# A change to a kernel

A Trainium2 kernel in Tile. Each change is traced through the code before it is run; then its result is given, and at the end why.

## The inputs

The reference program's inputs, by name, type and shape:

~~~text
L0_attn_x: float32 [16, 256, 128]
L0_attn_W_qkv: float32 [128, 384]
L0_attn_ln_gamma: float32 [8]
L0_attn_ln_beta: float32 [8]
L0_attn_W_proj: float32 [128, 128]
L0_attn_b_proj: float32 [128]
L0_ffn_Wqkv: float32 [6, 128, 3072]
L0_ffn_q_scale: float32 [6, 64]
L0_ffn_k_scale: float32 [6, 64]
L0_ffn_Wo: float32 [6, 1024, 128]
L0_ffn_ln_g: float32 [6, 128]
L0_ffn_ln_b: float32 [6, 128]
L0_ffn_W1: float32 [6, 128, 682]
L0_ffn_b1: float32 [6, 682]
L0_ffn_W2: float32 [6, 341, 128]
L0_ffn_b2: float32 [6, 128]
~~~

## The kernel

This version passes the check below. Parts that the changes do not touch are left out, as marked.

~~~python
from contextlib import ExitStack
import numpy as np
import concourse.bass as bass
import concourse.tile as tile
from concourse import mybir
from concourse.masks import make_identity
from concourse._compat import with_exitstack
F32 = mybir.dt.float32
FR = mybir.dt.float32r
HP = mybir.dt.float16
BF = mybir.dt.bfloat16
AF = mybir.ActivationFunctionType
ALU = mybir.AluOpType
AX = mybir.AxisListType
PSUM = bass.MemoryType.PSUM
DEPTH = 6
LAYERS = 6
WB = 2
NV = 3
NK, NQ = 2, 3
LAG_S, LAG_A, LAG_W = 1, 2, 4
OFF_S, OFF_A, OFF_W, OFF_F = -0.5, 0.3, 0.5, 0.0
LOAD_AT = 9
LASTG = 1
TAIL = True
LASTA, LASTS = 1, 1
SPLIT = (3, 1, 1, 2, 1)
SPLIT0 = (2, 2, 2, 1, 1)
USE = dict(p=0, s=1, a=2, v=3, t=3, w=1, f=4)
LQ0, LH0, LS0, LO0, LN0 = 2, 4, 6, 7, 9
F0 = (0.3, 0.3, 0.6, 0.4, 0.6, 0.3)
NB = 16
NG = 4
GB = 4
H = 16
EPS = 1e-5
CHUNKS = ((0, 128), (128, 128), (256, 85))
QPRE = 2.0
KPRE = 4.0
MAXK = 16.0
MASK = 32768.0
PK = 192
VPRE = 16.0
WOPRE = 64.0
@with_exitstack
def kernel_body(
# ... lines 47 to 63 left out
    b2,
    tabs,
    selk,
    selq,
    edges,
    gk,
    out,
):
    nc = tc.nc
    V, S, G, T = nc.vector, nc.scalar, nc.gpsimd, nc.tensor
    dma = nc.sync.dma_start
    const = ctx.enter_context(tc.tile_pool(name="const", bufs=1))
    dpool = ctx.enter_context(tc.tile_pool(name="dram", bufs=1, space=bass.MemoryType.DRAM))
    ident = const.tile([128, 128], F32, name="ident")
    make_identity(nc, ident)
    onesm = const.tile([128, 128], F32, name="onesm")
    G.memset(onesm, 1.0 / 128.0)
    center = const.tile([128, 128], F32, name="center")
    V.tensor_tensor(center, ident, onesm, ALU.subtract)
    epst = const.tile([128, 1], F32, name="epst")
    G.memset(epst, EPS)
    tiny = const.tile([128, 1], F32, name="tiny")
    G.memset(tiny, 1e-36)
    gkt = const.tile([128, 1], F32, name="gkt")
    dma(gkt, gk)
    xg = [const.tile([128, GB, 257], F32, name=f"xg{g}") for g in range(NG)]
    for g in range(NG):
        G.memset(xg[g][64:128, :, 0:1], 0.0)
    r1d = [dpool.tile([128, 8, 128], F32, name=f"r1d{g}") for g in range(NG)]
    edge = const.tile([128, 144], HP, name="edge")
    dma(edge, edges)
    wpool = ctx.enter_context(tc.tile_pool(name="wpool", bufs=1))
    w2t = wpool.tile([128, 3, 128], F32, name="w2t")
    G.memset(w2t, 0.0)
    b1t = wpool.tile([128, 2, 3], F32, name="b1t")
    G.memset(b1t, 0.0)
    w1hl = wpool.tile([128, 2, 2, 384], FR, name="w1hl")
    wohl = wpool.tile([128, 2, 8, 128], HP, name="wohl")
    b2t = wpool.tile([128, 1], F32, name="b2t")
    wq = [wpool.tile([128, 2, 512], FR, name=f"wqkv{n}") for n in range(6)]
    tqs = {}
    def load_qkv(i, n):
        raw = wpool.tile([128, 512], F32, name="wraw", bufs=2)
        dma(raw, wqkv[i][:, n * 512 : n * 512 + 512])
        V.tensor_copy(wq[n][:, 0], raw)
        G.tensor_tensor(wq[n][:, 1], raw, wq[n][:, 0].bitcast(F32), ALU.subtract)
    def load_tq(i):
        tq = wpool.tile([128, 2, 2, 2, 2, 32], F32, name="tq", bufs=2)
        raw = wpool.tile([128, 512], F32, name="wraw", bufs=2)
        tab = raw.rearrange("p (s j f g d) -> p s j f g d", s=2, j=2, f=2, g=2)
        dma(tab, tabs)
        raw = wpool.tile([128, 512], F32, name="wraw", bufs=2)
        for s, src in ((0, qsc), (1, ksc)):
            rep = raw[:, s * 64 : s * 64 + 64]
            dma(rep, src[i].partition_broadcast(128))
            for pt in range(2):
                V.tensor_tensor(
                    tq[:, s, pt],
                    tab[:, s, pt],
                    rep.rearrange("p (f o d) -> p f o d", f=2, o=1).to_broadcast([128, 2, 2, 32]),
                    ALU.mult,
                )
        tqs[i] = tq
    def load_wo(i):
        for hb in range(2):
            rawf = wpool.tile([128, 4, 128], F32, name="wraw", bufs=2)
            dma(rawf, wo[i][:, hb * 4 : hb * 4 + 4])
            S.activation(wohl[:, 0, hb * 4 : hb * 4 + 4], rawf, AF.Copy, scale=WOPRE)
            V.scalar_tensor_tensor(
                wohl[:, 1, hb * 4 : hb * 4 + 4], rawf, WOPRE, wohl[:, 0, hb * 4 : hb * 4 + 4], ALU.mult, ALU.subtract
            )
    def column(dst, src):
        dma(dst, src.rearrange("(f o) -> f o", o=1))
    def load_w1(i, bank):
        gb = wpool.tile([128, 2], F32, name="gb", bufs=1)
        column(gb[:, 0:1], lng[i])
        column(gb[:, 1:2], lnb[i])
        for t in range(2):
            raw = wpool.tile([128, 512], F32, name="wraw", bufs=2)
# ... lines 143 to 158 left out
    def load_w2(i):
        for n, (a, k) in enumerate(CHUNKS):
            dma(w2t[0:k, n], w2[i][a : a + k])
        column(b2t, b2[i])
    S.preload_act_table_set("natural_log_exp_and_others")
    def merge(parts):
        todo = []
        for off, n, gen in parts:
            for c in range(n):
                todo.append(((c + off) / n, len(todo), gen))
        for _, _, gen in sorted(todo, key=lambda e: e[:2]):
            next(gen, None)
    def first_attention(p1, p2, p3, pqp, psp0, pop, pyp, ptp=None):
        ptp = ptp or pyp
        def rsqrt(dst, src, scale):
# ... lines 174 to 178 left out
            a = p3.tile([128, n], F32, name=f"rqa{n}")
            b = p3.tile([128, n], F32, name=f"rqb{n}")
# ... lines 181 to 187 left out
        def row_stats(xt, pre):
            mu = p3.tile([128, 4], F32, name=f"{pre}mu")
            rs = p3.tile([128, 4], F32, name=f"{pre}rs")
            sq = p3.tile([128, 128], F32, name="sq0")
            for t in range(4):
                S.activation(sq, xt[:, t], AF.Copy, scale=-1.0 / 128.0, accum_out=mu[:, t : t + 1])
            for t in range(4):
                S.activation(sq, xt[:, t], AF.Square, bias=mu[:, t : t + 1], accum_out=rs[:, t : t + 1])
            rsqrt(rs, rs, 1.0 / 128.0)
            return mu, rs
        U = {}
        class Unit:
            pass
        def load_x(u):
            e = U[u] = Unit()
            e.xt = p3.tile([128, 4, 128], F32, name="xt", bufs=5)
            dma(e.xt, x_in[2 * u : 2 * u + 2].rearrange("b (j t) c -> t (b j) c", j=2))
        w0r = p1.tile([128, 384], F32, name="w0r", bufs=1)
        load_x(0)
        dma(w0r, w0)
        wp = p3.tile([128, 2, 128], F32, name="wp", bufs=1)
        for c in range(2):
            dma(wp[c * 64 : c * 64 + 64], wp0)
        gam = p1.tile([128, 8], F32, name="gam", bufs=1)
        bet = p1.tile([128, 8], F32, name="bet", bufs=1)
        bpt = p3.tile([128, 128], F32, name="bpt", bufs=1)
# ... lines 214 to 216 left out
        pm = pqp.tile([128, 512], F32, name="pq")
# ... lines 218 to 220 left out
        wm = p1.tile([128, 32], F32, name="wm", bufs=1)
# ... lines 222 to 224 left out
        w0hl = p1.tile([128, 2, 384], FR, name="w0hl", bufs=1)
# ... lines 226 to 228 left out
        v0 = [p3.tile([128, 2, 8, 18], HP, name=f"v0_{t}", bufs=1) for t in range(NV0)]
# ... lines 230 to 232 left out
        def stage_load(u):
# ... lines 234 to 237 left out
            e.rv = p1.tile([128, 4], F32, name="rv")
            V.tensor_scalar(e.rv, e.rs, VPRE, None, ALU.mult)
            yield
            e.xnt = p1.tile([128, 2, 4, 128], FR, name="xnt")
            pt = ptp.tile([128, 4, 128], F32, name="pt" if ptp is not pyp else "py")
# ... lines 243 to 248 left out
        def stage_qkv(u):
            e = U[u]
            e.qk = p1.tile([128, 4, 256], F32, name="qk")
            for t in range(4):
                pq = pqp.tile([128, 512], F32, name="pq")
# ... lines 254 to 263 left out
            sq = p1.tile([128, 128, 8], F32, name="sqk")
            S.activation(sq, qk3, AF.Square)
            sm = p1.tile([128, 128], F32, name="sm")
# ... lines 267 to 272 left out
        def stage_heads(u):
            e = U[u]
            e.hl = []
            for s in range(2):
                src = e.qk[:, :, s * 128 : s * 128 + 128].rearrange("p t (h d) -> p t h d", d=8)
                hl = p1.tile([128, 4, 16, 4, 8], HP, name=f"hl{s}")
# ... lines 279 to 286 left out
                tr = p2.tile([128, 4, 4, 128], HP, name=f"tr{s}")
# ... lines 288 to 292 left out
        def stage_soft(u, n2):
            e = U[u]
            p0 = p2.tile([128, 2, 8, 128], F32, name="p0")
            for n in range(2):
                t = 2 * n2 + n
                for jj in range(2):
                    ps = psp0.tile([128, 4, 2, 64], F32, name="ps")
# ... lines 300 to 311 left out
                    nm = p2.tile([128, 8], F32, name="nm0", bufs=4)
# ... lines 313 to 322 left out
            for n in range(2):
                pf = p0[:, n]
                S.activation(pf, pf, AF.Exp)
                ph = p2.tile([128, 2, 8, 128], HP, name="ph")
                S.copy(ph[:, 0], pf)
                G.tensor_tensor(ph[:, 1], pf, ph[:, 0], ALU.subtract)
                e.pt[n] = p3.tile([128, 16, 128], HP, name="pt0", bufs=3)
                nc.sync.dma_start_transpose(e.pt[n], ph.rearrange("p l m k -> p (l m k)"))
                yield
        def stage_out(u, n2):
            e = U[u]
            for n in range(2):
# ... lines 335 to 337 left out
                o0 = p3.tile([128, 2, 8, 8], F32, name="o0")
                for c in range(2):
                    r = slice(64 * c, 64 * c + 64)
                    po = pop.tile([128, 8, 18], F32, name="po")
# ... lines 342 to 345 left out
                    rc = p3.tile([128, 8], F32, name="rc0")
# ... lines 347 to 356 left out
                py = pyp.tile([128, 512], F32, name="py")
                T.transpose(py[:, 0:128], o0.rearrange("p c a b -> p (c a b)"), ident)
                ot0 = p3.tile([128, 128], F32, name="ot0")
                S.copy(ot0, py[:, 0:128])
                py = pyp.tile([128, 512], F32, name="py")
# ... lines 362 to 373 left out
        def stage_norm(u):
# ... lines 375 to 378 left out
            xn = p3.tile([128, 4, 128], F32, name="xn")
# ... lines 380 to 383 left out
            pt = ptp.tile([128, 4, 128], F32, name="pt" if ptp is not pyp else "py")
# ... lines 385 to 390 left out
        NU = 8
        for k in range(2 * NU + LN0):
# ... lines 393 to 407 left out
            if LAYERS and k == LOAD_AT + 7:
                load_tq(0)
                load_wo(0)
                load_w1(0, lambda: pqp.tile([128, 512], F32, name="pq"))
                load_w2(0)
    def layernorm_half(sq, dst, src, bank):
        pm = bank()
        n = src.shape[1]
        T.matmul(pm.rearrange("p (b t) -> p b t", b=n), center, src, start=True, stop=True)
        S.activation(sq, pm, AF.Square)
        pm = bank()
        T.matmul(pm, onesm, sq, start=True, stop=True)
        S.activation(sq, pm, AF.Ln, bias=epst)
        S.activation(sq, sq, AF.Exp, scale=-0.5)
        V.tensor_tensor(
            dst.rearrange("p (b t) -> p b t", b=n), src, sq.rearrange("p (b t) -> p b t", b=n), ALU.mult
        )
    with ExitStack() as st:
        fas = [st.enter_context(tc.tile_pool(name=f"fa{n}", bufs=2)) for n in range(3)]
        fps = [
            st.enter_context(tc.tile_pool(name=f"fp{n}", bufs=k, space=PSUM)) for n, k in enumerate(SPLIT0)
        ]
        first_attention(*fas, *fps)
    banks = [ctx.enter_context(tc.tile_pool(name=f"bank{n}", bufs=k, space=PSUM)) for n, k in enumerate(SPLIT)]
    def bank(kind):
        n = USE[kind]
        return banks[n].tile([128, 512], F32, name=f"bank{n}")
    front = ctx.enter_context(tc.tile_pool(name="front", bufs=WB))
    keep = ctx.enter_context(tc.tile_pool(name="keep", bufs=1))
    hold = ctx.enter_context(tc.tile_pool(name="hold", bufs=1))
    work = ctx.enter_context(tc.tile_pool(name="work", bufs=WB))
    kas = [keep.tile([128, H * 160 + 32], HP, name=f"kas{n}") for n in range(NV)]
    for n in range(NV):
        G.memset(kas[n][:, 0 : H * 160].rearrange("p (h k) -> p h k", k=160)[:, :, 128:160], 0.0)
        G.memset(kas[n][:, H * 160 :], 0.0)
    vbs = [keep.tile([128, H, 65], F32, name=f"vb{n}") for n in range(NV)]
    for n in range(NV):
        G.memset(vbs[n][:, :, 64:65], 1.0 / VPRE)
    kms = [keep.tile([128, H * PK + 32], HP, name=f"kms{n}") for n in range(NK)]
    qms = [hold.tile([128, H, 128], HP, name=f"qms{n}") for n in range(NQ)]
    for n in range(NK):
        G.memset(kms[n][:, H * PK :], 0.0)
    def fill(n):
        if n < NK:
            dma(
                kms[n][64:128, 0 : H * PK].rearrange("p (h k) -> p h k", k=PK),
                selk.unsqueeze(1).to_broadcast([64, H, PK]),
            )
        if n < NQ:
            dma(qms[n][64:128], selq.unsqueeze(1).to_broadcast([64, H, 128]))
    tiles = {}
    total = LAYERS * 32
    class Tl:
        pass
    def stage_x(t):
        i, r = divmod(t, 32)
        g, r = divmod(r, 8)
        b, j = divmod(r, 2)
        d = tiles[t] = Tl()
        d.t, d.i, d.g, d.b, d.j = t, i, g, b, j
        if j == 0:
            xhl = front.tile([128, 2, 2, 4, 32], FR, name="xhl", bufs=2)
            xb = xg[g][:, b, 0:256].rearrange("p (j w t) -> p j w t", j=2, w=4)[:, :, ::-1]
            S.copy(xhl[:, 0], xb)
            V.tensor_tensor(xhl[:, 1], xb, xhl[:, 0].bitcast(F32), ALU.subtract)
            d.xhl = xhl.rearrange("p a j s t -> p a j (s t)")
        else:
            d.xhl = tiles[t - 1].xhl
    def project(d, n):
        pp = bank("p")
        for q, (a, c) in enumerate(((0, 0), (0, 1), (1, 0))):
            T.matmul(pp, d.xhl[:, a, d.j], wq[n][:, c], start=(q == 0), stop=(q == 2))
        if d.t % 32 == 31 and d.i + 1 < LAYERS:
            load_qkv(d.i + 1, n)
        return pp
    def stage_p(t):
        d = tiles[t]
        tq = tqs[d.i]
        d.qt = front.tile([128, H, 128], HP, name="qt", bufs=3)
        d.km, d.qm = kms[t % NK], qms[t % NQ]
        d.ka = kas[t % NV]
        d.kat = d.ka[:, 0 : H * 160].rearrange("p (h k) -> p h k", k=160)
        for s in (1, 0):
            r = front.tile([128, 16], F32, name="r", bufs=3)
            mcs = []
            for hb in range(2):
                pp = project(d, 2 * s + hb)
                p4 = pp.rearrange("p (h f d) -> p h f d", f=2, d=32)
                prod = front.tile([128, 8, 2, 2, 32], F32, name="mc", bufs=2)
                V.tensor_tensor(
                    prod,
                    p4.unsqueeze(3).to_broadcast([128, 8, 2, 2, 32]),
                    tq[:, s, d.j].unsqueeze(1).to_broadcast([128, 8, 2, 2, 32]),
                    ALU.mult,
                )
                mc = front.tile([128, 8, 64], F32, name="sum", bufs=5)
                m2 = prod.rearrange("p h f g d -> p h f (g d)")
                sq = front.tile([128, 8, 64], F32, name="sq")
                S.activation(sq, pp.rearrange("p (h d) -> p h d", d=64), AF.Square)
                V.tensor_reduce(r[:, hb * 8 : hb * 8 + 8], sq, AX.X, ALU.add)
                (V if t % 2 and s and hb == 0 else G).tensor_tensor(mc, m2[:, :, 0], m2[:, :, 1], ALU.add)
                mcs.append(mc)
                if hb == 0:
                    yield
            S.activation(r, r, AF.Ln, bias=tiny)
            S.activation(r, r, AF.Exp, scale=-0.5)
            G.tensor_scalar(r, r, 1e12, None, ALU.min)
            for hb in range(2):
                mc = mcs[hb]
                rb = r[:, hb * 8 : hb * 8 + 8]
                G.tensor_tensor(mc, mc, rb.unsqueeze(2).to_broadcast([128, 8, 64]), ALU.mult)
                hl = front.tile([128, 8, 2, 64], HP, name="hl", bufs=4)
                hi, lo = hl[:, :, 1 - s], hl[:, :, s]
                S.copy(hi, mc)
                G.tensor_tensor(lo, mc, hi, ALU.subtract)
                hs = slice(hb * 8, hb * 8 + 8)
                dst = d.kat[:, hs, 0:128] if s else d.qt[:, hs]
                nc.sync.dma_start_transpose(dst, hl.rearrange("p h a d -> p (h a d)"))
            yield
        d.vb = vbs[t % NV]
        for hb in range(2):
            pp = project(d, 4 + hb)
            S.copy(d.vb[:, hb * 8 : hb * 8 + 8, 0:64], pp.rearrange("p (h d) -> p h d", d=64))
            if hb:
                if d.j:
                    p = tiles[t - 1]
                    V.tensor_scalar(d.kat[:, :, 128:160], p.kat[:, :, 0:32], gkt, None, ALU.mult)
            yield
    def spans(d, u):
        if u == 0:
            return 0, 96
        return 64, (96 if d.j else 64)
    def stage_s(t):
        d = tiles[t]
        nm = work.tile([128, 2, 8], F32, name="nm", bufs=3)
        dma(d.qm[0:64], d.qt[64:128])
        km = d.km[0:64, 0 : H * PK].rearrange("p (h k) -> p h k", k=PK)
        for u in range(2):
            dma(km[:, :, 96 * u : 96 * u + 96], d.kat[0:64, :, 64 * u : 64 * u + 96])
        kb = d.km[0:127, 0 : H * PK].rearrange("p (h w k) -> p h w k", w=6, k=32)
        for u in range(2):
            ps = bank("p" if t >= total - LASTS else "s").rearrange("p (m q) -> p m q", q=64)
            for m in range(8):
                for a in range(2):
                    for w in range(2):
                        h, r0, c0 = 2 * m + a, 64 * a + 32 * w, 64 * u + 32 * w
                        keys = kb[:, h, 3 * u + w : 3 * u + w + 2]
                        if c0 == 96 and d.j == 0:
                            keys = keys[:, 0:1].to_broadcast([127, 2, 32])
                        T.matmul(
                            ps[r0 : r0 + 32, m].rearrange("p (w k) -> p w k", w=2),
                            d.qm[0:127, h, c0 : c0 + 32],
                            keys,
                            start=True,
                            stop=True,
                        )
            V.tensor_reduce(nm[:, u], ps, AX.X, ALU.max, negate=True)
            yield
        d.va = work.tile([128, H, 65], F32, name="va", bufs=2)
        dma(d.va[0:64], d.vb[64:128])
        if d.j:
            dma(d.va[64:96], tiles[t - 1].vb[0:32])
        pm = bank("t")[0:16, 0:128]
        T.transpose(pm, nm.rearrange("p c m -> p (c m)"), ident)
        mr = work.tile([16, 2, 64], HP, name="mr", bufs=2)
        S.activation(mr, pm.rearrange("p (a q) -> p a q", a=2), AF.Copy, scale=1.0 / MAXK)
        for u in range(2):
            dma(
                d.qm[127:128].rearrange("p (m a) q -> p m a q", a=2)[:, :, :, 64 * u : 64 * u + 64],
                mr[8 * u : 8 * u + 8],
            )
        yield
    def stage_a(t):
        d = tiles[t]
        ohl = work.tile([128, 2, 2, 8, 64], HP, name="ohl", bufs=2)
        pts, ofs = {}, {}
        def scores(u, a):
            k0, rows = spans(d, u)
            if a == 0:
                pts[u] = work.tile([96, 2, 8, 64], F32, name="pt", bufs=2)
            pa = bank("p" if t >= total - LASTA else "a").rearrange("p (m q) -> p m q", q=64)
            for f in range(2):
                for m in range(8):
                    h = 2 * m + a
                    c0 = (h * PK + 96 * u, h * 160 + k0)[f]
                    w = (d.km, d.ka)[f][:, c0 : c0 + 128]
                    q = (d.qm, d.qt)[f][:, h, u * 64 : u * 64 + 64]
                    T.matmul(pa[:, m], w, q, start=(f == 0 and m == 0), stop=False)
            T.matmul(
                pa[:, :, 0:64:63],
                edge[:, 0:128],
                edge[:, 128:144].rearrange("p (m q) -> p m q", q=2),
                start=False,
                stop=True,
            )
            S.activation(pts[u][:rows, a], pa[:rows], AF.Exp)
        def values(u, mb):
            _, rows = spans(d, u)
            vv = d.va if u else d.vb
            po = bank("v")[:, 0:260].rearrange("p (m d) -> p m d", d=65)
            for m in range(4):
                for a in range(2):
                    mm = mb * 4 + m
                    T.matmul(
                        po[64 * a : 64 * a + 64, m],
                        pts[u][:rows, a, mm],
                        vv[:rows, mm * 2 + a],
                        start=True,
                        stop=True,
                    )
            rc = work.tile([128, 4], F32, name="rc", bufs=4)
            V.reciprocal(rc, po[:, :, 64])
            if mb == 0:
                ofs[u] = work.tile([128, 8, 64], F32, name="of", bufs=2)
            of = ofs[u][:, mb * 4 : mb * 4 + 4]
            V.tensor_tensor(of, po[:, :, 0:64], rc.unsqueeze(2).to_broadcast([128, 4, 64]), ALU.mult)
            if mb == 1:
                S.copy(ohl[:, 0, u], ofs[u])
                V.tensor_tensor(ohl[:, 1, u], ofs[u], ohl[:, 0, u], ALU.subtract)
        for f, *p in (
            (scores, 0, 0),
            (scores, 0, 1),
            (scores, 1, 0),
            (values, 0, 0),
            (scores, 1, 1),
            (values, 0, 1),
            (values, 1, 0),
            (values, 1, 1),
        ):
            f(*p)
            if (f, *p) == (values, 1, 1):
                d.ot = work.tile([128, 2, 2, 4, 128], HP, name="ot", bufs=2)
                nc.sync.dma_start_transpose(
                    d.ot.rearrange("p l c m q -> p (l c m) q"), ohl.rearrange("p l c m d -> p (l c m d)")
                )
            yield
    def stage_w(t):
        d = tiles[t]
        py = bank("w")
        n = 0
        for pq in range(4):
            for hp in range(2):
                for l, e in ((0, 0), (0, 1), (1, 0)):
                    T.matmul(
                        py[:, 0:128].rearrange("p (c q) -> p c q", c=2),
                        wohl[:, e, pq * 2 + hp],
                        d.ot[:, l, :, pq, hp * 64 : hp * 64 + 64],
                        start=(n == 0),
                        stop=(n == 23),
                    )
                    n += 1
        yv = py[:, 0:128].rearrange("p (s t) -> p s t", t=32)
        for a in range(2):
            r = slice(64 * a, 64 * a + 64)
            c0 = 128 * d.j + a
            xv = xg[d.g][r, d.b, c0 : c0 + 128].rearrange("p (w t) -> p w t", t=32)[:, ::-1]
            V.scalar_tensor_tensor(xv, yv[r], 1.0 / (VPRE * WOPRE), xv, ALU.mult, ALU.add)
        if t % 32 == 31 and d.i + 1 < LAYERS:
            load_wo(d.i + 1)
        yield
    def emit_out(b, nb):
        g, k = divmod(b, GB)
        n = 2 * nb
        pool, name, bufs = (front, "sum", 5) if b >= NB - 2 else (work, "of", 2)
        r1 = pool.tile([128, 4, 128], F32, name=name, bufs=bufs)[:, 0:n]
        dma(r1, r1d[g][:, 2 * k : 2 * k + n])
        pool, name, bufs = (front, "sum", 5) if b >= NB - 2 else (work, "gt", 1)
        yt = pool.tile([128, 12 if name == "gt" else 4, 128], F32, name=name, bufs=bufs)[:, 0:n]
        for a in range(2):
            r = slice(64 * a, 64 * a + 64)
            pm = bank("p")[:, 0:256].rearrange("p (t c) -> p t c", c=64)[:, 0:n]
            for t in range(n):
                c0 = t % 2 * 128 + a
                T.transpose(pm[:, t], xg[g][r, k + t // 2, c0 : c0 + 128], ident[r, r])
            V.tensor_tensor(yt[:, :, r], pm, r1[:, :, r], ALU.add)
        dma(out[b : b + nb].rearrange("b (j t) c -> t (b j) c", j=2), yt)
    def stage_f(i, b, nb):
        last = i == LAYERS - 1
        final = b + nb == NB
        w = 256 * nb
        turn = []
        def psum():
            kind = "f"
            if last and b == NB - 1:
                turn.append(0)
                kind = "asf"[len(turn) % 3]
            elif last and b >= NB - 2 * LASTG:
                kind = "p"
            return bank(kind)[:, 0:w]
        g, k = divmod(b, GB)
        if last and b == NB - 1:
            xhl = front.tile([128, 2, 512], FR, name="mc", bufs=2)[:, :, 0:w]
            xf = front.tile([128, 512], F32, name="sum", bufs=5)[:, 0:w]
        else:
            xhl = work.tile([128, 2, 512], FR, name="xnhl", bufs=1)[:, :, 0:w]
            xf = None
        gt = work.tile([128, 3, 512], F32, name="gt", bufs=1)[:, :, 0:w]
        if xf is None:
# ... lines 706 to 710 left out
        def proj(t, n):
            pm = psum()
            for q, (a, c) in enumerate(((0, 0), (0, 1), (1, 0))):
                T.matmul(pm, w1hl[:, c, t, n * 128 : n * 128 + 128], xhl[:, a], start=(q == 0), stop=(q == 2))
            return pm
# ... lines 716 to 733 left out
        pm = psum()
# ... lines 735 to 747 left out
    for t in range(total + LAG_W + 8 if LAYERS else 0):
        if t == 0:
            stage_x(0)
        fill(t)
        if t + 1 < total:
            if (t + 1) % 32 == 0:
                load_tq((t + 1) // 32)
            stage_x(t + 1)
        parts = []
        if t < total:
            parts.append((0.0, 6, stage_p(t)))
        if 0 <= t - LAG_S < total:
            parts.append((OFF_S, 3, stage_s(t - LAG_S)))
        if 0 <= t - LAG_A < total:
            parts.append((OFF_A, 8, stage_a(t - LAG_A)))
        if 0 <= t - LAG_W < total:
            parts.append((OFF_W, 1, stage_w(t - LAG_W)))
        f = t - LAG_W - 4
        if TAIL and f == total - 6:
            parts.append((OFF_F, 8, stage_f(LAYERS - 1, NB - 2, 1)))
        if TAIL and f == total - 4:
            ffn = stage_f(LAYERS - 1, NB - 1, 1)
# ... lines 770 to 777 left out
def _constants():
    f = np.float32
    half = np.arange(0, 64, 2, dtype=f)
    inv_freq = (f(1.0) / np.power(f(10000.0), (half / f(64)).astype(f))).astype(f)
    t = np.arange(256, dtype=f)
    ang = (t[:, None] * inv_freq[None, :]).astype(f)
    cos = np.cos(ang.astype(np.float64))
    sin = np.sin(ang.astype(np.float64))
    base = ((half + f(0.4 * 64)) / f(1.4 * 64)).astype(f).astype(np.float64)
    power = ((t - 128) / 16).astype(np.float64)
    scale = base[None, :] ** power[:, None]
    e = np.rint(4 * np.log2(base))
    tabs = np.zeros((128, 2, 2, 2, 2, 32), f)
    order = np.concatenate([np.arange(32 * w, 32 * w + 32) for w in (3, 2, 1, 0)])
    for pt in range(2):
        rows = pt * 128 + order
        fr = 2.0 ** (e if pt == 0 else -e)
        for s in range(2):
            m = scale[rows] * fr * QPRE if s == 0 else KPRE / (scale[rows] * fr)
            tabs[:, s, pt, 0, 0] = tabs[:, s, pt, 1, 1] = cos[rows] * m
            tabs[:, s, pt, 0, 1] = sin[rows] * m
            tabs[:, s, pt, 1, 0] = -sin[rows] * m
    gk = np.tile((2.0 ** (2 * e)).astype(f), 4)[:, None]
    r = np.arange(32)[:, None]
    kk = np.arange(32)[None, :]
    gt, lt = kk > r, kk < r
    al, no = np.ones((32, 32), bool), np.zeros((32, 32), bool)
    even = np.concatenate([gt, lt, al, gt, lt, al], 1)
    odd = np.concatenate([al, gt, lt, al, gt, lt], 1)
    both = even[0:1] & odd[31:32]
    rows = np.concatenate([even[1:31], odd[1:31], both, even[31:32], odd[0:1]])
    selk = np.zeros((64, PK), np.float16)
    selk[:63] = np.where(rows, -MASK, 0.0)
    selk[63] = MAXK
    selq = np.zeros((64, 128), np.float16)
    for w in range(4):
        for q in range(32):
            if w % 2:
                row = 62 if q == 0 else 60 if q == 31 else 29 + q
            else:
                row = 60 if q == 0 else 61 if q == 31 else q - 1
            selq[row, 32 * w + q] = MASK
    edges = np.zeros((128, 144), np.float16)
    edges[0, 95] = edges[1, 0] = -MASK
    edges[0, 128::2] = edges[1, 129::2] = MASK
    return {"tabs": tabs, "selk": selk, "selq": selq, "edges": edges, "gk": gk}
_INS = [
# ... lines 825 to 841 left out
_OUTS = [((16, 256, 128), "float32")]
def kernel(**inputs):
# ... lines 844 to 847 left out
    def add(name, a):
        a = np.ascontiguousarray(a)
        arrays[name] = a
        args.append(nc.dram_tensor(name, a.shape, mybir.dt.from_np(a.dtype), kind="ExternalInput").ap())
    for name in _INS:
        a = np.asarray(inputs[name])
        if name == "L0_attn_W_proj":
            a = a.reshape(8, 2, 8, 128).transpose(0, 2, 1, 3).reshape(64, 2, 128)
        if name == "L0_ffn_Wo":
            a = a.reshape(DEPTH, 4, 2, 2, 64, 128).transpose(0, 2, 4, 1, 3, 5).reshape(DEPTH, 128, 8, 128)
        add(f"in_{name}_dram", a)
    for name, a in _constants().items():
        add(f"const_{name}_dram", a)
    for i, (shape, dtype) in enumerate(_OUTS):
        dt = mybir.dt.from_np(np.dtype(dtype))
        args.append(nc.dram_tensor(f"out_{i}_dram", shape, dt, kind="ExternalOutput").ap())
# ... lines 864 to 869 left out
~~~

## The check

Each version is built for the chip and then run in the instruction-level simulator with its race detector on. The run must end, and the outputs must be finite and agree with the reference within bounds. A version can fail by a data race, a semaphore race, a deadlock, NaN or inf, wrong values, a read of memory that it has not written, or a refusal by the build. The simulator fills memory that was never written with NaN and refuses most reads of bytes that still belong to an earlier tile. Tile gives a tile its slot at its first write; tiles of one tag take their slots in the order in which the code first writes them, while other ready work may be reordered; a deadlock over slots is found when the kernel is built.

## Change 1, to the kernel above

~~~diff
--- before.py
+++ after.py
@@ -17,16 +17,15 @@
 LAYERS = 6
 WB = 2
 NV = 3
-NK, NQ = 2, 3
-LAG_S, LAG_A, LAG_W = 1, 2, 4
-OFF_S, OFF_A, OFF_W, OFF_F = -0.5, 0.3, 0.5, 0.0
+NSUM = 8
+LAG_T, LAG_S, LAG_V, LAG_W = 1, 1, 2, 4
+OFF_T, OFF_S, OFF_V, OFF_W, OFF_F = -1.5, 1.0, 0.3, 0.5, 0.0
 LOAD_AT = 9
 LASTG = 1
 TAIL = True
-LASTA, LASTS = 1, 1
-SPLIT = (3, 1, 1, 2, 1)
+SPLIT = (2, 1, 2, 2, 1)
 SPLIT0 = (2, 2, 2, 1, 1)
-USE = dict(p=0, s=1, a=2, v=3, t=3, w=1, f=4)
+USE = dict(p=0, t=1, s=2, v=3, w=4, f=4)
 LQ0, LH0, LS0, LO0, LN0 = 2, 4, 6, 7, 9
 F0 = (0.3, 0.3, 0.6, 0.4, 0.6, 0.3)
 NB = 16
@@ -37,9 +36,7 @@
 CHUNKS = ((0, 128), (128, 128), (256, 85))
 QPRE = 2.0
 KPRE = 4.0
-MAXK = 16.0
-MASK = 32768.0
-PK = 192
+MASK = 1e30
 VPRE = 16.0
 WOPRE = 64.0
 @with_exitstack
@@ -63,10 +60,7 @@
     w2,
     b2,
     tabs,
-    selk,
-    selq,
-    edges,
-    gk,
+    masks,
     out,
 ):
     nc = tc.nc
@@ -84,14 +78,10 @@
     G.memset(epst, EPS)
     tiny = const.tile([128, 1], F32, name="tiny")
     G.memset(tiny, 1e-36)
-    gkt = const.tile([128, 1], F32, name="gkt")
-    dma(gkt, gk)
     xg = [const.tile([128, GB, 257], F32, name=f"xg{g}") for g in range(NG)]
     for g in range(NG):
         G.memset(xg[g][64:128, :, 0:1], 0.0)
     r1d = [dpool.tile([128, 8, 128], F32, name=f"r1d{g}") for g in range(NG)]
-    edge = const.tile([128, 144], HP, name="edge")
-    dma(edge, edges)
     wpool = ctx.enter_context(tc.tile_pool(name="wpool", bufs=1))
     w2t = wpool.tile([128, 3, 128], F32, name="w2t")
     G.memset(w2t, 0.0)
@@ -434,27 +424,20 @@
         return banks[n].tile([128, 512], F32, name=f"bank{n}")
     front = ctx.enter_context(tc.tile_pool(name="front", bufs=WB))
     keep = ctx.enter_context(tc.tile_pool(name="keep", bufs=1))
-    hold = ctx.enter_context(tc.tile_pool(name="hold", bufs=1))
     work = ctx.enter_context(tc.tile_pool(name="work", bufs=WB))
-    kas = [keep.tile([128, H * 160 + 32], HP, name=f"kas{n}") for n in range(NV)]
+    identr = keep.tile([128, 128], FR, name="identr")
+    V.tensor_copy(identr, ident)
+    identb = keep.tile([128, 128], BF, name="identb")
+    V.tensor_copy(identb, ident)
+    maskf = keep.tile([128, 2, 64], F32, name="maskf")
+    dma(maskf, masks)
+    maskb = keep.tile([128, 2, 64], BF, name="maskb")
+    V.tensor_copy(maskb, maskf)
+    vbs = [keep.tile([128, 2, 8, 65], F32, name=f"vb{n}") for n in range(NV)]
     for n in range(NV):
-        G.memset(kas[n][:, 0 : H * 160].rearrange("p (h k) -> p h k", k=160)[:, :, 128:160], 0.0)
-        G.memset(kas[n][:, H * 160 :], 0.0)
-    vbs = [keep.tile([128, H, 65], F32, name=f"vb{n}") for n in range(NV)]
-    for n in range(NV):
-        G.memset(vbs[n][:, :, 64:65], 1.0 / VPRE)
-    kms = [keep.tile([128, H * PK + 32], HP, name=f"kms{n}") for n in range(NK)]
-    qms = [hold.tile([128, H, 128], HP, name=f"qms{n}") for n in range(NQ)]
-    for n in range(NK):
-        G.memset(kms[n][:, H * PK :], 0.0)
-    def fill(n):
-        if n < NK:
-            dma(
-                kms[n][64:128, 0 : H * PK].rearrange("p (h k) -> p h k", k=PK),
-                selk.unsqueeze(1).to_broadcast([64, H, PK]),
-            )
-        if n < NQ:
-            dma(qms[n][64:128], selq.unsqueeze(1).to_broadcast([64, H, 128]))
+        G.memset(vbs[n][:, :, :, 64:65], 1.0 / VPRE)
+    vw0 = [keep.tile([128, 8, 65], F32, name=f"vw0_{j}") for j in range(2)]
+    G.memset(vw0[0], 0.0)
     tiles = {}
     total = LAYERS * 32
     class Tl:
@@ -469,7 +452,7 @@
             xhl = front.tile([128, 2, 2, 4, 32], FR, name="xhl", bufs=2)
             xb = xg[g][:, b, 0:256].rearrange("p (j w t) -> p j w t", j=2, w=4)[:, :, ::-1]
             S.copy(xhl[:, 0], xb)
-            V.tensor_tensor(xhl[:, 1], xb, xhl[:, 0].bitcast(F32), ALU.subtract)
+            G.tensor_tensor(xhl[:, 1], xb, xhl[:, 0].bitcast(F32), ALU.subtract)
             d.xhl = xhl.rearrange("p a j s t -> p a j (s t)")
         else:
             d.xhl = tiles[t - 1].xhl
@@ -483,10 +466,7 @@
     def stage_p(t):
         d = tiles[t]
         tq = tqs[d.i]
-        d.qt = front.tile([128, H, 128], HP, name="qt", bufs=3)
-        d.km, d.qm = kms[t % NK], qms[t % NQ]
-        d.ka = kas[t % NV]
-        d.kat = d.ka[:, 0 : H * 160].rearrange("p (h k) -> p h k", k=160)
+        d.nat = {}
         for s in (1, 0):
             r = front.tile([128, 16], F32, name="r", bufs=3)
             mcs = []
@@ -500,12 +480,12 @@
                     tq[:, s, d.j].unsqueeze(1).to_broadcast([128, 8, 2, 2, 32]),
                     ALU.mult,
                 )
-                mc = front.tile([128, 8, 64], F32, name="sum", bufs=5)
+                mc = front.tile([128, 8, 64], F32, name="sum", bufs=NSUM)
                 m2 = prod.rearrange("p h f g d -> p h f (g d)")
                 sq = front.tile([128, 8, 64], F32, name="sq")
                 S.activation(sq, pp.rearrange("p (h d) -> p h d", d=64), AF.Square)
                 V.tensor_reduce(r[:, hb * 8 : hb * 8 + 8], sq, AX.X, ALU.add)
-                (V if t % 2 and s and hb == 0 else G).tensor_tensor(mc, m2[:, :, 0], m2[:, :, 1], ALU.add)
+                G.tensor_tensor(mc, m2[:, :, 0], m2[:, :, 1], ALU.add)
                 mcs.append(mc)
                 if hb == 0:
                     yield
@@ -516,146 +496,150 @@
                 mc = mcs[hb]
                 rb = r[:, hb * 8 : hb * 8 + 8]
                 G.tensor_tensor(mc, mc, rb.unsqueeze(2).to_broadcast([128, 8, 64]), ALU.mult)
-                hl = front.tile([128, 8, 2, 64], HP, name="hl", bufs=4)
-                hi, lo = hl[:, :, 1 - s], hl[:, :, s]
-                S.copy(hi, mc)
-                G.tensor_tensor(lo, mc, hi, ALU.subtract)
-                hs = slice(hb * 8, hb * 8 + 8)
-                dst = d.kat[:, hs, 0:128] if s else d.qt[:, hs]
-                nc.sync.dma_start_transpose(dst, hl.rearrange("p h a d -> p (h a d)"))
+            d.nat[s] = mcs
             yield
-        d.vb = vbs[t % NV]
+        d.vb = vb = vbs[t % NV]
         for hb in range(2):
             pp = project(d, 4 + hb)
-            S.copy(d.vb[:, hb * 8 : hb * 8 + 8, 0:64], pp.rearrange("p (h d) -> p h d", d=64))
-            if hb:
-                if d.j:
-                    p = tiles[t - 1]
-                    V.tensor_scalar(d.kat[:, :, 128:160], p.kat[:, :, 0:32], gkt, None, ALU.mult)
-            yield
-    def spans(d, u):
-        if u == 0:
-            return 0, 96
-        return 64, (96 if d.j else 64)
+            S.copy(
+                vb[:, :, hb * 4 : hb * 4 + 4, 0:64],
+                pp.rearrange("p (m a d) -> p a m d", a=2, d=64),
+            )
+            if hb == 0:
+                yield
+        d.v31 = work.tile([128, 8, 65], F32, name="v31", bufs=2)
+        d.vw2 = work.tile([128, 8, 65], F32, name="vw2", bufs=2)
+        d.vw0 = vw0[d.j]
+        dma(d.v31[64:128], vb[0:64, 1])
+        dma(d.v31[0:64], vb[64:128, 0])
+        for a in range(2):
+            dma(d.vw2[64 * a : 64 * a + 64], vb[32:96, a])
+            dma(d.vw0[64 * a : 64 * a + 32], vb[96:128, a])
+            if d.j:
+                dma(d.vw0[64 * a + 32 : 64 * a + 64], tiles[t - 1].vb[0:32, a])
+        yield
+    def stage_t(t):
+        d = tiles[t]
+        d.kt = front.tile([128, 8, 128], F32, name="kt", bufs=4)
+        d.qt = front.tile([128, 8, 128], F32, name="qt", bufs=2)
+        for s, dst in ((1, d.kt), (0, d.qt)):
+            for hb in range(2):
+                pt = bank("t").rearrange("p (m q) -> p m q", q=128)
+                src = d.nat[s][hb].rearrange("p (m a) d -> p m (a d)", a=2)
+                for m in range(4):
+                    T.transpose(pt[:, m], src[:, m], ident)
+                S.copy(dst[:, hb * 4 : hb * 4 + 4], pt)
+                yield
     def stage_s(t):
         d = tiles[t]
-        nm = work.tile([128, 2, 8], F32, name="nm", bufs=3)
-        dma(d.qm[0:64], d.qt[64:128])
-        km = d.km[0:64, 0 : H * PK].rearrange("p (h k) -> p h k", k=PK)
-        for u in range(2):
-            dma(km[:, :, 96 * u : 96 * u + 96], d.kat[0:64, :, 64 * u : 64 * u + 96])
-        kb = d.km[0:127, 0 : H * PK].rearrange("p (h w k) -> p h w k", w=6, k=32)
-        for u in range(2):
-            ps = bank("p" if t >= total - LASTS else "s").rearrange("p (m q) -> p m q", q=64)
-            for m in range(8):
+        pss = []
+        for a in range(2):
+            ps = bank("s").rearrange("p (m k) -> p m k", k=64)
+            T.matmul(
+                ps,
+                identb,
+                maskb[:, d.j].unsqueeze(1).to_broadcast([128, 8, 64]),
+                start=True,
+                stop=False,
+                skip_group_check=True,
+            )
+            pss.append(ps)
+        for m in range(8):
+            for s in range(4):
                 for a in range(2):
-                    for w in range(2):
-                        h, r0, c0 = 2 * m + a, 64 * a + 32 * w, 64 * u + 32 * w
-                        keys = kb[:, h, 3 * u + w : 3 * u + w + 2]
-                        if c0 == 96 and d.j == 0:
-                            keys = keys[:, 0:1].to_broadcast([127, 2, 32])
+                    r = slice(64 * a, 64 * a + 64)
+                    q = slice(32 * s, 32 * s + 32)
+                    n = 2 if s < 3 else 1
+                    T.matmul(
+                        pss[a][q, m, 0 : 32 * n],
+                        d.qt[r, m, q],
+                        d.kt[r, m, 32 * s : 32 * s + 32 * n],
+                        start=False,
+                        stop=False,
+                        skip_group_check=True,
+                    )
+                if s == 3 and d.j:
+                    for a in range(2):
+                        r = slice(64 * a, 64 * a + 64)
                         T.matmul(
-                            ps[r0 : r0 + 32, m].rearrange("p (w k) -> p w k", w=2),
-                            d.qm[0:127, h, c0 : c0 + 32],
-                            keys,
-                            start=True,
-                            stop=True,
+                            pss[a][q, m, 32:64],
+                            d.qt[r, m, q],
+                            tiles[t - 1].kt[r, m, 0:32],
+                            start=False,
+                            stop=False,
+                            skip_group_check=True,
                         )
-            V.tensor_reduce(nm[:, u], ps, AX.X, ALU.max, negate=True)
-            yield
-        d.va = work.tile([128, H, 65], F32, name="va", bufs=2)
-        dma(d.va[0:64], d.vb[64:128])
-        if d.j:
-            dma(d.va[64:96], tiles[t - 1].vb[0:32])
-        pm = bank("t")[0:16, 0:128]
-        T.transpose(pm, nm.rearrange("p c m -> p (c m)"), ident)
-        mr = work.tile([16, 2, 64], HP, name="mr", bufs=2)
-        S.activation(mr, pm.rearrange("p (a q) -> p a q", a=2), AF.Copy, scale=1.0 / MAXK)
-        for u in range(2):
-            dma(
-                d.qm[127:128].rearrange("p (m a) q -> p m a q", a=2)[:, :, :, 64 * u : 64 * u + 64],
-                mr[8 * u : 8 * u + 8],
-            )
+        nms = []
+        for a in range(2):
+            nm = work.tile([128, 8], FR, name="nm", bufs=4)
+            V.tensor_reduce(nm, pss[a], AX.X, ALU.max, negate=True)
+            nms.append(nm)
         yield
-    def stage_a(t):
-        d = tiles[t]
-        ohl = work.tile([128, 2, 2, 8, 64], HP, name="ohl", bufs=2)
-        pts, ofs = {}, {}
-        def scores(u, a):
-            k0, rows = spans(d, u)
-            if a == 0:
-                pts[u] = work.tile([96, 2, 8, 64], F32, name="pt", bufs=2)
-            pa = bank("p" if t >= total - LASTA else "a").rearrange("p (m q) -> p m q", q=64)
-            for f in range(2):
-                for m in range(8):
-                    h = 2 * m + a
-                    c0 = (h * PK + 96 * u, h * 160 + k0)[f]
-                    w = (d.km, d.ka)[f][:, c0 : c0 + 128]
-                    q = (d.qm, d.qt)[f][:, h, u * 64 : u * 64 + 64]
-                    T.matmul(pa[:, m], w, q, start=(f == 0 and m == 0), stop=False)
+        d.p = work.tile([128, 8, 2, 64], F32, name="p", bufs=2)
+        for a in range(2):
             T.matmul(
-                pa[:, :, 0:64:63],
-                edge[:, 0:128],
-                edge[:, 128:144].rearrange("p (m q) -> p m q", q=2),
+                pss[a],
+                identr,
+                nms[a].unsqueeze(2).to_broadcast([128, 8, 64]),
                 start=False,
                 stop=True,
+                skip_group_check=True,
             )
-            S.activation(pts[u][:rows, a], pa[:rows], AF.Exp)
-        def values(u, mb):
-            _, rows = spans(d, u)
-            vv = d.va if u else d.vb
-            po = bank("v")[:, 0:260].rearrange("p (m d) -> p m d", d=65)
+            S.activation(d.p[:, :, a], pss[a], AF.Exp)
+        yield
+        d.pt = work.tile([128, 8, 128], F32, name="pt", bufs=2)
+        for mb in range(2):
+            pb = bank("t").rearrange("p (m q) -> p m q", q=128)
             for m in range(4):
-                for a in range(2):
-                    mm = mb * 4 + m
-                    T.matmul(
-                        po[64 * a : 64 * a + 64, m],
-                        pts[u][:rows, a, mm],
-                        vv[:rows, mm * 2 + a],
-                        start=True,
-                        stop=True,
-                    )
-            rc = work.tile([128, 4], F32, name="rc", bufs=4)
-            V.reciprocal(rc, po[:, :, 64])
-            if mb == 0:
-                ofs[u] = work.tile([128, 8, 64], F32, name="of", bufs=2)
-            of = ofs[u][:, mb * 4 : mb * 4 + 4]
-            V.tensor_tensor(of, po[:, :, 0:64], rc.unsqueeze(2).to_broadcast([128, 4, 64]), ALU.mult)
-            if mb == 1:
-                S.copy(ohl[:, 0, u], ofs[u])
-                V.tensor_tensor(ohl[:, 1, u], ofs[u], ohl[:, 0, u], ALU.subtract)
-        for f, *p in (
-            (scores, 0, 0),
-            (scores, 0, 1),
-            (scores, 1, 0),
-            (values, 0, 0),
-            (scores, 1, 1),
-            (values, 0, 1),
-            (values, 1, 0),
-            (values, 1, 1),
-        ):
-            f(*p)
-            if (f, *p) == (values, 1, 1):
-                d.ot = work.tile([128, 2, 2, 4, 128], HP, name="ot", bufs=2)
+                T.transpose(pb[:, m], d.p[:, mb * 4 + m].rearrange("p a k -> p (a k)"), ident)
+            S.copy(d.pt[:, mb * 4 : mb * 4 + 4], pb)
+            yield
+    def stage_v(t):
+        d = tiles[t]
+        ohl = work.tile([128, 2, 8, 2, 64], HP, name="ohl", bufs=2)
+        vv = {
+            (0, 0): d.vb[:, 0],
+            (2, 1): d.vb[:, 1],
+            (0, 1): d.v31,
+            (2, 0): d.v31,
+            (1, 0): d.vw2,
+            (1, 1): d.vw2,
+            (3, 0): d.vw0,
+            (3, 1): d.vw0,
+        }
+        for mb in range(2):
+            po = [bank("v")[:, 0:260].rearrange("p (m d) -> p m d", d=65) for a in range(2)]
+            for m in range(4):
+                for s in range(4):
+                    for a in range(2):
+                        r = slice(64 * a, 64 * a + 64)
+                        q = slice(32 * s, 32 * s + 32)
+                        mm = mb * 4 + m
+                        T.matmul(po[a][q, m], d.pt[r, mm, q], vv[s, a][r, mm], start=True, stop=True)
+            of = work.tile([128, 4, 2, 64], F32, name="of", bufs=2)
+            for a in range(2):
+                rc = work.tile([128, 4], F32, name="rc", bufs=4)
+                V.reciprocal(rc, po[a][:, :, 64])
+                V.tensor_tensor(
+                    of[:, :, a], po[a][:, :, 0:64], rc.unsqueeze(2).to_broadcast([128, 4, 64]), ALU.mult
+                )
+            h = slice(mb * 4, mb * 4 + 4)
+            S.copy(ohl[:, 0, h], of)
+            G.tensor_tensor(ohl[:, 1, h], of, ohl[:, 0, h], ALU.subtract)
+            if mb:
+                d.ot = work.tile([128, 2, 8, 128], HP, name="ot", bufs=2)
                 nc.sync.dma_start_transpose(
-                    d.ot.rearrange("p l c m q -> p (l c m) q"), ohl.rearrange("p l c m d -> p (l c m d)")
+                    d.ot.rearrange("p l m q -> p (l m) q"), ohl.rearrange("p l m a d -> p (l m a d)")
                 )
             yield
     def stage_w(t):
         d = tiles[t]
         py = bank("w")
         n = 0
-        for pq in range(4):
-            for hp in range(2):
-                for l, e in ((0, 0), (0, 1), (1, 0)):
-                    T.matmul(
-                        py[:, 0:128].rearrange("p (c q) -> p c q", c=2),
-                        wohl[:, e, pq * 2 + hp],
-                        d.ot[:, l, :, pq, hp * 64 : hp * 64 + 64],
-                        start=(n == 0),
-                        stop=(n == 23),
-                    )
-                    n += 1
+        for m in range(8):
+            for l, e in ((0, 0), (0, 1), (1, 0)):
+                T.matmul(py[:, 0:128], wohl[:, e, m], d.ot[:, l, m], start=(n == 0), stop=(n == 23))
+                n += 1
         yv = py[:, 0:128].rearrange("p (s t) -> p s t", t=32)
         for a in range(2):
             r = slice(64 * a, 64 * a + 64)
@@ -668,10 +652,10 @@
     def emit_out(b, nb):
         g, k = divmod(b, GB)
         n = 2 * nb
-        pool, name, bufs = (front, "sum", 5) if b >= NB - 2 else (work, "of", 2)
+        pool, name, bufs = (front, "sum", NSUM) if b >= NB - 2 else (work, "of", 2)
         r1 = pool.tile([128, 4, 128], F32, name=name, bufs=bufs)[:, 0:n]
         dma(r1, r1d[g][:, 2 * k : 2 * k + n])
-        pool, name, bufs = (front, "sum", 5) if b >= NB - 2 else (work, "gt", 1)
+        pool, name, bufs = (front, "sum", NSUM) if b >= NB - 2 else (work, "gt", 1)
         yt = pool.tile([128, 12 if name == "gt" else 4, 128], F32, name=name, bufs=bufs)[:, 0:n]
         for a in range(2):
             r = slice(64 * a, 64 * a + 64)
@@ -690,14 +674,14 @@
             kind = "f"
             if last and b == NB - 1:
                 turn.append(0)
-                kind = "asf"[len(turn) % 3]
+                kind = "tvf"[len(turn) % 3]
             elif last and b >= NB - 2 * LASTG:
                 kind = "p"
             return bank(kind)[:, 0:w]
         g, k = divmod(b, GB)
         if last and b == NB - 1:
             xhl = front.tile([128, 2, 512], FR, name="mc", bufs=2)[:, :, 0:w]
-            xf = front.tile([128, 512], F32, name="sum", bufs=5)[:, 0:w]
+            xf = front.tile([128, 512], F32, name="sum", bufs=NSUM)[:, 0:w]
         else:
             xhl = work.tile([128, 2, 512], FR, name="xnhl", bufs=1)[:, :, 0:w]
             xf = None
@@ -748,20 +732,20 @@
     for t in range(total + LAG_W + 8 if LAYERS else 0):
         if t == 0:
             stage_x(0)
-        fill(t)
         if t + 1 < total:
             if (t + 1) % 32 == 0:
                 load_tq((t + 1) // 32)
             stage_x(t + 1)
         parts = []
-        if t < total:
-            parts.append((0.0, 6, stage_p(t)))
-        if 0 <= t - LAG_S < total:
-            parts.append((OFF_S, 3, stage_s(t - LAG_S)))
-        if 0 <= t - LAG_A < total:
-            parts.append((OFF_A, 8, stage_a(t - LAG_A)))
-        if 0 <= t - LAG_W < total:
-            parts.append((OFF_W, 1, stage_w(t - LAG_W)))
+        for lag, off, n, stage in (
+            (0, 0.0, 6, stage_p),
+            (LAG_T, OFF_T, 4, stage_t),
+            (LAG_S, OFF_S, 4, stage_s),
+            (LAG_V, OFF_V, 2, stage_v),
+            (LAG_W, OFF_W, 1, stage_w),
+        ):
+            if 0 <= t - lag < total:
+                parts.append((off, n, stage(t - lag)))
         f = t - LAG_W - 4
         if TAIL and f == total - 6:
             parts.append((OFF_F, 8, stage_f(LAYERS - 1, NB - 2, 1)))
@@ -786,41 +770,21 @@
     base = ((half + f(0.4 * 64)) / f(1.4 * 64)).astype(f).astype(np.float64)
     power = ((t - 128) / 16).astype(np.float64)
     scale = base[None, :] ** power[:, None]
-    e = np.rint(4 * np.log2(base))
     tabs = np.zeros((128, 2, 2, 2, 2, 32), f)
     order = np.concatenate([np.arange(32 * w, 32 * w + 32) for w in (3, 2, 1, 0)])
     for pt in range(2):
         rows = pt * 128 + order
-        fr = 2.0 ** (e if pt == 0 else -e)
         for s in range(2):
-            m = scale[rows] * fr * QPRE if s == 0 else KPRE / (scale[rows] * fr)
+            m = scale[rows] * QPRE if s == 0 else KPRE / scale[rows]
             tabs[:, s, pt, 0, 0] = tabs[:, s, pt, 1, 1] = cos[rows] * m
             tabs[:, s, pt, 0, 1] = sin[rows] * m
             tabs[:, s, pt, 1, 0] = -sin[rows] * m
-    gk = np.tile((2.0 ** (2 * e)).astype(f), 4)[:, None]
-    r = np.arange(32)[:, None]
-    kk = np.arange(32)[None, :]
-    gt, lt = kk > r, kk < r
-    al, no = np.ones((32, 32), bool), np.zeros((32, 32), bool)
-    even = np.concatenate([gt, lt, al, gt, lt, al], 1)
-    odd = np.concatenate([al, gt, lt, al, gt, lt], 1)
-    both = even[0:1] & odd[31:32]
-    rows = np.concatenate([even[1:31], odd[1:31], both, even[31:32], odd[0:1]])
-    selk = np.zeros((64, PK), np.float16)
-    selk[:63] = np.where(rows, -MASK, 0.0)
-    selk[63] = MAXK
-    selq = np.zeros((64, 128), np.float16)
-    for w in range(4):
-        for q in range(32):
-            if w % 2:
-                row = 62 if q == 0 else 60 if q == 31 else 29 + q
-            else:
-                row = 60 if q == 0 else 61 if q == 31 else q - 1
-            selq[row, 32 * w + q] = MASK
-    edges = np.zeros((128, 144), np.float16)
-    edges[0, 95] = edges[1, 0] = -MASK
-    edges[0, 128::2] = edges[1, 129::2] = MASK
-    return {"tabs": tabs, "selk": selk, "selq": selq, "edges": edges, "gk": gk}
+    i = np.arange(32)[:, None]
+    k = np.arange(32)[None, :]
+    both = np.concatenate([k > i, k < i], 1)
+    first = np.concatenate([k > i, k < 32 + 0 * i], 1)
+    masks = np.stack([np.concatenate([both] * 3 + [last]) for last in (first, both)], 1)
+    return {"tabs": tabs, "masks": np.where(masks, -MASK, 0.0).astype(f)}
 _INS = [
     "L0_attn_x",
     "L0_attn_W_qkv",
@@ -854,7 +818,7 @@
         if name == "L0_attn_W_proj":
             a = a.reshape(8, 2, 8, 128).transpose(0, 2, 1, 3).reshape(64, 2, 128)
         if name == "L0_ffn_Wo":
-            a = a.reshape(DEPTH, 4, 2, 2, 64, 128).transpose(0, 2, 4, 1, 3, 5).reshape(DEPTH, 128, 8, 128)
+            a = a.reshape(DEPTH, 8, 128, 128).transpose(0, 2, 1, 3)
         add(f"in_{name}_dram", a)
     for name, a in _constants().items():
         add(f"const_{name}_dram", a)
~~~

### Trace

1. Hunks in order.
- Constants: NSUM=8; stages T, S, V, W with new lags and offsets; SPLIT becomes (2,1,2,2,1); USE gets p, t, s, v, w, f; MASK is 1e30; MAXK and PK go.
- Arguments: `masks` replaces selk, selq, edges, gk; tiles gkt and edge go.
- Setup: identr (FR), identb and maskb (BF), maskf, new vbs layout [128,2,8,65], vw0 pair; kas, kms, qms and `fill` go.
- stage_x: low half moves to gpsimd.
- stage_p: tag sum has 8 slots; no hl split or transposing DMA; `d.nat` keeps the mc tiles; v31, vw2, vw0 are filled by DMA.
- New stage_t: PE transposes into kt (4 slots) and qt (2 slots) through bank t.
- stage_s rewritten: two s banks, mask matmul, scores, maximum, exp, transpose into pt.
- stage_v replaces stage_a; stage_w uses 24 full matmuls.
- emit_out, stage_f: sum slots and bank kinds.
- Main loop: a table of stages. `_constants` and the Wo reshape follow.

2. PSUM totals. 2+1+2+2+1 is 8 banks of 2 KiB, which is all eight. Tag s holds both `pss` tiles of one tile, so tile t+1 waits for the exp of tile t. In stage_v two po tiles fill tag v. Kind w and kind f share pool 4, one bank, used in sequence. No count is exceeded.

3. SBUF. Removed per partition: kas 3×5184, kms 2×6208, qms 3×4096, old qt 3×4096, hl 4×2048, va 2×4160, about 69 KB. Added: kt 16384, qt 8192, sum 3×2048, v31, vw2 and vw0 at 4160 each, p 8192, small constants, about 53 KB. The total falls.

4. Do row tiles collide in a PSUM bank? In stage_s, a=0 uses rows 0-63 and a=1 rows 64-127, and they write `pss[0]` and `pss[1]`, different banks. stage_v writes `po[a]` likewise. The Trainium skill (PSUM) warns of two row tiles in one bank; the separate banks close that between a=0 and a=1.

5. Accumulation bits. The mask matmul with start=True covers all 128 partitions and 512 columns of the bank, so every bit there is set, and all later matmuls into it have start=False and add. For the first tile with j=0, columns 32:64 of quadrant 3 receive only the mask, -1e30, which exp turns to 0 after the maximum is added. Finite, and closed by the `first` mask in `_constants`.

6. Value operands. For j=0, `vw0[0]` rows 32-63 and 96-127 come from `G.memset(vw0[0], 0.0)`, rows 0-31 and 64-95 from the DMA. For j=1, all four 32-row pieces are written. v31 and vw2 are written over both 64-row halves. Column 64 of vbs comes from the memset of 1/VPRE, and the DMAs copy all 65 columns. All are written before stage_v.

7. Operand legality. Identb with maskb is BF with BF; identr with nm is FR with FR, nm being written as FR by a maximum, not a sum. GpSimd instructions touch only SBUF (`of`, `ohl`, `xg`, `m2`). Nothing printed is refused; what the builder does with `skip_group_check` is not shown.

8. In which order does the code write stage_t and stage_s of one tile? LAG_T and LAG_S are both 1, so at loop t=1 `stage_t(0)` and `stage_s(0)` sit in one `parts` list. `merge` gives each step the key `(c + off) / n`.
- stage_t: n=4, off -1.5: -0.375, -0.125, 0.125, 0.375.
- stage_s: n=4, off 1.0: 0.25, 0.5, 0.75, 1.0.

Sorted: T0, T1, T2, S0 (0.25), T3 (0.375), S1.

9. What does each step contain? In stage_t the yield stands inside `for hb`, so T0 and T1 write kt m 0-3 and 4-7, T2 writes qt m 0-3, and T3 writes qt m 4-7. In stage_s the first yield stands after the `nms` loop. So S0 issues every score matmul for m 0 to 7, with `d.qt[r, m, q]` as the stationary operand. For m=4 to 7 those reads precede, in program order, the copy `S.copy(dst[:, hb * 4 : hb * 4 + 4], pt)` of T3.

10. Could another line order it? `d.nat[0]` and `d.nat[1]` were both finished in the previous iteration, so nothing delays T3, yet nothing moves it up either. Dependencies follow the order in which the code is traced: the read comes first, so the later write becomes a write after read and waits for the matmuls. The Python generator cannot run T3 earlier, since `next(gen, None)` takes one step per sorted entry. There is no cycle: T3 needs bank t and the end of S0's reads, and S0 needs nothing from T3.

11. What is in the bytes? At t=1 qt is the first tile of its tag, its slot taken by T2, which writes bytes 0-2047 per partition; bytes 2048-4095 have no write in this tile. They are either untouched or carry data of the released first_attention pools. At a middle trip, t=50, the same half of the slot holds qt of tile 47, an earlier tile. The same order holds on every trip, last included, since the keys are constants.

12. Remaining places. kt: `tiles[t - 1].kt` with 4 slots is alive at stage_s. `tiles[t - 1].vb` with NV=3 is alive in stage_p. The stage_w layout of m, a, q matches the plain Wo reshape to 128 rows per m. Lines of stage_f are partly left out and do not bear on this.

13. Forecast. The read of qt m 4-7 ahead of its write is certain on every schedule and is met at the first tile. It should show as a read of bytes not written for that tile, or of an earlier tile. NaN further on or wrong values would be later forms of the same fault.

Verdict before the run: it reads memory that it has not written, or goes out of bounds (chance of passing: 4 in 100).

### Result

The version read memory that it had not written, or went out of bounds.

~~~text
RuntimeError: Attempt to read data for sbuf tensor qt_5116 (id: 511) accessed memory that's potentially conflicting with
  - tr0_3847 (line 277, id: 394)
~~~

## Why change 1 failed

Another version passed the same check. Against the failing version:

~~~diff
--- before.py
+++ after.py
@@ -19,7 +19,7 @@
 NV = 3
 NSUM = 8
 LAG_T, LAG_S, LAG_V, LAG_W = 1, 1, 2, 4
-OFF_T, OFF_S, OFF_V, OFF_W, OFF_F = -1.5, 1.0, 0.3, 0.5, 0.0
+OFF_T, OFF_S, OFF_V, OFF_W, OFF_F = -2.5, 1.0, 0.3, 0.5, 0.0
 LOAD_AT = 9
 LASTG = 1
 TAIL = True
~~~

`merge` sorts steps by `(c + off) / n`. Both `LAG_T` and `LAG_S` are 1, so `stage_t` and `stage_s` of one tile share a loop trip. With `OFF_T` -1.5 and n=4, the `stage_t` keys are -0.375, -0.125, 0.125, 0.375; `stage_s` begins at 0.25.

The first `stage_s` step is therefore written before the last `stage_t` step. It issues every score matmul, reading `d.qt[r, m, q]` for m 0 to 7. Only the third `stage_t` step has written `qt` by then: m 0 to 3, 2048 of 4096 bytes per partition. The copy for m 4 to 7 comes later, as a write after that read.

In the message the bytes of `qt_5116` still belong to `tr0`, an earlier tile of the released `first_attention` pools. The message does not name m; the first offending read is likely m=4.

The deciding rule comes from the code (the sort keys) and from the check's stated refusal. The repair's `OFF_T` of -2.5 gives keys -0.625, -0.375, -0.125, 0.125, all below 0.25. It cures the order and does not merely silence the check.

A chip would be harmed too: the emitted program has the matmuls consume stale bytes for the queries of half of the heads (m 4 to 7), giving wrong scores (not run).

The trace in hindsight. The forecast was right, and by the real cause. Steps 8 and 9 decided it: the sort gives T0, T1, T2, S0, T3, and S0 holds all eight m while T3 still owes `qt` m 4 to 7.

Recounted: the keys, 2048 bytes per half of `qt`, tile 47 as the earlier owner at t=50, 69056 bytes removed and 52928 added, eight banks.

Step 11 left open whether the bytes were untouched or held released data; the message names `tr0`, so the latter. Step 10's doubt whether another line orders the copy first is settled: none does. The pass of the other version leaves no simulator fault in steps 2 to 7 and 12. Step 12 sets the left-out lines of `stage_f` aside; they are not printed, and its other statements do not rest on them.

To carry over. When a change puts a producer stage and its consumer at the same lag in an interleaved schedule, compute the sort keys and check that the producer's last step falls before the consumer's first step that reads its data.
